# Retiming unit 2's normalisation and routing beats, moving its squares reduction to VectorE, new expert-piece rates, and new pacing of the result gathers on GpSimd

A Trainium2 kernel in raw Bass, reviewed for correctness before it was run.

## The reference

~~~python
import numpy as np
import jax
import jax.numpy as jnp
def _softmax(x, axis=-1):
    return jax.nn.softmax(x, axis=axis)
def _gelu(x):
    return jax.nn.gelu(x, approximate=True)
def _silu(x):
    return jax.nn.silu(x)
def _sigmoid(x):
    return jax.nn.sigmoid(x)
def _layernorm(x, axis=-1, eps=1e-05):
    m = jnp.mean(x, axis=axis, keepdims=True)
    v = jnp.var(x, axis=axis, keepdims=True)
    return (x - m) / jnp.sqrt(v + eps)
def _scatter_add(tgt, idx, src, axis=0):
    return tgt.at[idx].add(src)
def _segment_sum(src, seg, n):
    return jax.ops.segment_sum(src, seg, n)
kernel_name = 'mk_vit_tower_d1_tok_img256_r4_9300f0'
def setup_inputs(seed: int=0):
    np.random.seed(seed)
    _w = jnp.asarray
    def _rec_inputs():
        import jax
        import jax.numpy as jnp
        _rk = jax.random.key(seed)
        x = 7.22013e-05 + 1.00017 * jax.random.normal(jax.random.fold_in(_rk, 1), (4, 1, 1024, 64), jnp.float32)
        return x
    x = _rec_inputs()
    def _L0_tok_setup():
        import jax, jax.numpy as jnp
        import numpy as np
        T, D_IN, D_INT, D_OUT, B = (1024, 64, 64, 64, 8)
        key = jax.random.key(seed)
        ks = jax.random.split(key, 12)
        s_in = 1.0 / np.sqrt(D_IN)
        s_int = 1.0 / np.sqrt(D_INT)
        return {'x_batched': jax.random.normal(ks[0], (B, 1, T, D_IN), dtype=jnp.float32), 'd_gamma_batched': jax.random.uniform(ks[1], (T, T), dtype=jnp.float32), 'Wq': jax.random.uniform(ks[2], (D_IN, D_INT), jnp.float32, -s_in, s_in), 'bq': jax.random.uniform(ks[3], (D_INT,), jnp.float32, -s_in, s_in), 'Wk': jax.random.uniform(ks[4], (D_IN, D_INT), jnp.float32, -s_in, s_in), 'bk': jax.random.uniform(ks[5], (D_INT,), jnp.float32, -s_in, s_in), 'Wv': jax.random.uniform(ks[6], (D_IN, D_INT), jnp.float32, -s_in, s_in), 'bv': jax.random.uniform(ks[7], (D_INT,), jnp.float32, -s_in, s_in), 'Wo': jax.random.uniform(ks[8], (D_INT, D_OUT), jnp.float32, -s_int, s_int), 'bo': jax.random.uniform(ks[9], (D_OUT,), jnp.float32, -s_int, s_int), 'prelu_a': jnp.float32(0.25)}
    _L0_tok_all = _L0_tok_setup()
    _L0_tok_in = {k: v for k, v in _L0_tok_all.items() if k in ('d_gamma_batched', 'Wq', 'bq', 'Wk', 'bk', 'Wv', 'bv', 'Wo', 'bo', 'prelu_a')}
    del _L0_tok_all
    def _L0_attn_setup():
        import jax, jax.numpy as jnp
        import numpy as np
        from jax import lax
        def _scan_combine(c1, c2):
            a1, b1 = c1
            a2, b2 = c2
            return (a1 * a2, a2 * b1 + b2)
        key = jax.random.key(seed)
        ks = jax.random.split(key, 6)
        B, L, Cin, N, Cout = (4, 1024, 64, 128, 64)
        s = 0.02
        return {'x': jax.random.normal(ks[0], (B, L, Cin), dtype=jnp.float32), 'Wx': jax.random.normal(ks[1], (Cin, N), dtype=jnp.float32) * s, 'bx': jnp.zeros((N,), dtype=jnp.float32), 'Wbc': jax.random.normal(ks[2], (Cin, 2 * N), dtype=jnp.float32) * s, 'bbc': jnp.zeros((2 * N,), dtype=jnp.float32), 'Wd': jax.random.normal(ks[3], (Cin, N), dtype=jnp.float32) * s, 'bd': jnp.zeros((N,), dtype=jnp.float32), 'Wy': jax.random.normal(ks[4], (N, Cout), dtype=jnp.float32) * s, 'by': jnp.zeros((Cout,), dtype=jnp.float32)}
    _L0_attn_all = _L0_attn_setup()
    _L0_attn_in = {k: v for k, v in _L0_attn_all.items() if k in ('Wx', 'bx', 'Wbc', 'bbc', 'Wd', 'bd', 'Wy', 'by')}
    del _L0_attn_all
    def _L0_ffn_setup():
        import jax, jax.numpy as jnp
        import numpy as np
        D_MODEL = 64
        N_EXPERTS = 16
        HIDDEN = 128
        SCALE = 0.02
        key = jax.random.key(seed)
        ks = jax.random.split(key, 5)
        x = jax.random.normal(ks[0], (4, 2048, D_MODEL), dtype=jnp.float32)
        gate_w = jax.random.normal(ks[1], (D_MODEL, N_EXPERTS), dtype=jnp.float32) * SCALE
        gate_b = jnp.zeros((N_EXPERTS,), dtype=jnp.float32)
        w1 = jax.random.normal(ks[2], (N_EXPERTS, D_MODEL, HIDDEN), dtype=jnp.float32) * SCALE
        w2 = jax.random.normal(ks[3], (N_EXPERTS, D_MODEL, HIDDEN), dtype=jnp.float32) * SCALE
        w3 = jax.random.normal(ks[4], (N_EXPERTS, HIDDEN, D_MODEL), dtype=jnp.float32) * SCALE
        return {'x': x, 'gate_w': gate_w, 'gate_b': gate_b, 'w1': w1, 'w2': w2, 'w3': w3}
    _L0_ffn_all = _L0_ffn_setup()
    _L0_ffn_in = {k: v for k, v in _L0_ffn_all.items() if k in ('gate_w', 'gate_b', 'w1', 'w2', 'w3')}
    del _L0_ffn_all
    return {'x': x, 'L0_tok_d_gamma_batched': _L0_tok_in['d_gamma_batched'], 'L0_tok_Wq': _L0_tok_in['Wq'], 'L0_tok_bq': _L0_tok_in['bq'], 'L0_tok_Wk': _L0_tok_in['Wk'], 'L0_tok_bk': _L0_tok_in['bk'], 'L0_tok_Wv': _L0_tok_in['Wv'], 'L0_tok_bv': _L0_tok_in['bv'], 'L0_tok_Wo': _L0_tok_in['Wo'], 'L0_tok_bo': _L0_tok_in['bo'], 'L0_tok_prelu_a': _L0_tok_in['prelu_a'], 'L0_attn_Wx': _L0_attn_in['Wx'], 'L0_attn_bx': _L0_attn_in['bx'], 'L0_attn_Wbc': _L0_attn_in['Wbc'], 'L0_attn_bbc': _L0_attn_in['bbc'], 'L0_attn_Wd': _L0_attn_in['Wd'], 'L0_attn_bd': _L0_attn_in['bd'], 'L0_attn_Wy': _L0_attn_in['Wy'], 'L0_attn_by': _L0_attn_in['by'], 'L0_ffn_gate_w': _L0_ffn_in['gate_w'], 'L0_ffn_gate_b': _L0_ffn_in['gate_b'], 'L0_ffn_w1': _L0_ffn_in['w1'], 'L0_ffn_w2': _L0_ffn_in['w2'], 'L0_ffn_w3': _L0_ffn_in['w3']}
def reference(x, L0_tok_d_gamma_batched, L0_tok_Wq, L0_tok_bq, L0_tok_Wk, L0_tok_bk, L0_tok_Wv, L0_tok_bv, L0_tok_Wo, L0_tok_bo, L0_tok_prelu_a, L0_attn_Wx, L0_attn_bx, L0_attn_Wbc, L0_attn_bbc, L0_attn_Wd, L0_attn_bd, L0_attn_Wy, L0_attn_by, L0_ffn_gate_w, L0_ffn_gate_b, L0_ffn_w1, L0_ffn_w2, L0_ffn_w3):
    import jax
    import jax.numpy as jnp
    def _L0_tok_ref(x_batched, d_gamma_batched, Wq, bq, Wk, bk, Wv, bv, Wo, bo, prelu_a):
        import jax, jax.numpy as jnp
        import numpy as np
        T, D_IN, D_INT, D_OUT, B = (1024, 64, 64, 64, 8)
        x = x_batched.reshape(x_batched.shape[0], T, D_IN)
        q = x @ Wq + bq
        k = x @ Wk + bk
        v = x @ Wv + bv
        scores = jnp.einsum('btd,bsd->bts', q, k)
        retained = jnp.einsum('bts,bsd->btd', d_gamma_batched * scores, v)
        y = retained @ Wo + bo
        out = jnp.where(y >= 0, y, prelu_a * y)
        return out
    def _L0_attn_ref(x, Wx, bx, Wbc, bbc, Wd, bd, Wy, by):
        import jax, jax.numpy as jnp
        import numpy as np
        from jax import lax
        def _scan_combine(c1, c2):
            a1, b1 = c1
            a2, b2 = c2
            return (a1 * a2, a2 * b1 + b2)
        x_proj = x @ Wx + bx
        BC = x @ Wbc + bbc
        delta = x @ Wd + bd
        Bm, C = jnp.split(BC, 2, axis=-1)
        A_bar = jnp.exp(-jax.nn.softplus(delta))
        B_bar = (1.0 - A_bar) * Bm
        u = B_bar * x_proj
        _, h = lax.associative_scan(_scan_combine, (A_bar, u), axis=1)
        y = C * h
        return y @ Wy + by
    def _L0_ffn_ref(x, gate_w, gate_b, w1, w2, w3):
        import jax, jax.numpy as jnp
        import numpy as np
        D_MODEL = 64
        N_EXPERTS = 16
        HIDDEN = 128
        SCALE = 0.02
        n_experts = w1.shape[0]
        logits = jnp.einsum('bsd,de->bse', x, gate_w) + gate_b
        probs = jax.nn.softmax(logits, axis=-1)
        top_probs, top_idx = jax.lax.top_k(probs, 2)
        top_probs = top_probs / jnp.sum(top_probs, axis=-1, keepdims=True)
        dispatch = jnp.sum(jax.nn.one_hot(top_idx, n_experts, dtype=x.dtype) * top_probs[..., None], axis=-2)
        h1 = jnp.einsum('bsd,edh->bseh', x, w1)
        h2 = jnp.einsum('bsd,edh->bseh', x, w2)
        hidden = jax.nn.silu(h1) * h2
        expert_out = jnp.einsum('bseh,eho->bseo', hidden, w3)
        return jnp.einsum('bseo,bse->bso', expert_out, dispatch)
    h = _L0_tok_ref(x, L0_tok_d_gamma_batched, L0_tok_Wq, L0_tok_bq, L0_tok_Wk, L0_tok_bk, L0_tok_Wv, L0_tok_bv, L0_tok_Wo, L0_tok_bo, L0_tok_prelu_a)
    h = h + _L0_attn_ref(_layernorm(h, axis=-1), L0_attn_Wx, L0_attn_bx, L0_attn_Wbc, L0_attn_bbc, L0_attn_Wd, L0_attn_bd, L0_attn_Wy, L0_attn_by)
    h = h + _L0_ffn_ref(_layernorm(h, axis=-1), L0_ffn_gate_w, L0_ffn_gate_b, L0_ffn_w1, L0_ffn_w2, L0_ffn_w3)
    return h
_drawn_inputs = setup_inputs
def setup_inputs(seed=0):
    import zlib
    import numpy as np
    out = dict(_drawn_inputs(seed))
    spreads = {'L0_attn_bx': (0.0, 0.8),
     'L0_attn_bbc': (0.0, 0.8),
     'L0_attn_bd': (0.0, 2.0),
     'L0_attn_by': (0.0, 2.0),
     'L0_ffn_gate_b': (0.0, 2.0)}
    factors = {'L0_tok_bo': 42.662,
     'L0_attn_Wx': 8.0,
     'L0_attn_Wbc': 8.0,
     'L0_attn_Wd': 8.0,
     'L0_attn_Wy': 8.0,
     'L0_ffn_gate_w': 8.0,
     'L0_ffn_w1': 8.0,
     'L0_ffn_w2': 8.0,
     'L0_ffn_w3': 8.0}
    for name, (base, spread) in spreads.items():
        noise = np.random.default_rng([zlib.crc32(name.encode()), seed]).standard_normal(out[name].shape)
        drawn = base * np.exp(spread * noise) if base else spread * noise
        out[name] = jnp.asarray(drawn.astype(out[name].dtype))
    for name, factor in factors.items():
        out[name] = (out[name] * factor).astype(out[name].dtype)
    return out
~~~

## The kernel before

This version passed the check below.

Parts that the change does not touch are left out, as marked.

~~~python
from contextlib import ExitStack
import concourse.bass as bass
from concourse import mybir
F32 = mybir.dt.float32
BF16 = mybir.dt.bfloat16
I32 = mybir.dt.int32
ALU = mybir.AluOpType
ACT = mybir.ActivationFunctionType
AX_X = mybir.AxisListType.X
PE_ENGINE = mybir.EngineType.PE
SP_ENGINE = mybir.EngineType.SP
P = 128
NB, T, D = 4, 1024, 64
CH = 128
NE, HID = 16, 128
HALVES, UNITS = 2, 4
LAST = UNITS - 1
BH = NB // HALVES
CW = T // 2
JT = T // P
UT = BH * CW // P
TT = UT // BH
STEPS = JT
ALL_STEPS = UNITS * STEPS
DENSE_UNIT = 3
ROUTED_UNITS = (0, 1, 2)
PARTS = len(ROUTED_UNITS)
GB = 4
PAIRS = GB // 2
OWN = NE
OWN_GROUPS = OWN // GB
SHARED = 2 * UT
GROUPS = (OWN + SHARED) // GB
ROUTED = PARTS * GROUPS
def part_of(u):
    return ROUTED_UNITS.index(u)
def part_and_group(n):
    return divmod(n, GROUPS)
SHARED_NO = {n: i for i, n in enumerate(n for n in range(ROUTED) if part_and_group(n)[1] >= OWN_GROUPS)}
SHARED_AT = {i: n for n, i in SHARED_NO.items()}
DENSE = 2 * NE
ALL_GROUPS = ROUTED + DENSE
ALL_PAIRS = ALL_GROUPS // 2
EPS = 1e-5
LAST_TILES = 4
COMBINES = UT // LAST_TILES
D0, X0, B0, C0, SSMCOLS = 0, 128, 256, 384, 512
BK, BQ, BX, BB, BC, BD, PRELU, BO, BY, NVEC = 0, 1, 2, 3, 4, 5, 6, 7, 8, 9
NEG_A, NEG_BO, HALF_BD, NDER = 0, 1, 2, 3
VW, VB, VO, VCOLS = 0, 128, 256, 320
CG = P + 2 * NE
BEAT = {
    "relu": (1, 1), "sq1": (2, 2), "std1": (2, 4), "tanh_table": (6, 4), "turned": (4, 4), "tanh": (14, 6),
    "keep": (15, 11), "half": (21, 21), "sqrt_table": (14, 15), "sq2": (18, 18), "std2": (18, 18), "h": (20, 21),
    "center1": (2, 2), "turn": (5, 6), "d": (7, 7), "x": (8, 8), "b": (10, 12), "c": (12, 14), "out": (15, 16),
    "center2": (16, 17), "turn_h": (20, 19), "count": (24, 21), "owner_row": (27, 14), "prelu": (0, 0),
    "var1": (0, 3), "scale1": (5, 4), "xs": (9, 10), "bx": (11, 12), "scan0": (12, 14), "scan1": (12, 15),
    "read": (13, 15), "residual": (14, 15), "var2": (17, 18), "scale2": (18, 18), "rows2": (18, 1), "rows2_late": (20, 1),
    "logits": (19, 18), "mark0": (19, 19), "one0": (22, 19), "mark1": (22, 20), "one1": (22, 21), "place": (25, 24),
    "slots": (25, 24), "spread": (25, 27), "owners": (30, 35), "weights": (24, 22), "dispatch": (4, 22),
}
ROUTING = ("count", "owner_row", "place", "slots", "spread", "owners")
DENSE_WORK = ("dispatch",)
MIX_LAG = 1
MIX_BUFS = 3
PV_LAG = 3
UB = 2 * STEPS
BEATS = UNITS * UB - 2 + PV_LAG + max(last for _, last in BEAT.values()) + 1
FIRST_PROJ_BEAT = 2
PROJ1_BEATS = {5: "V", 7: "K0", 8: "Q0", 9: "K1", 10: "Q1"}
GATE_W_BEAT = 12
SLOT_BUFS = 3
ACT_BUFS = 4
WEIGHTS_AFTER = (-2, -2, -2, -2, 3, 3, 3, 6, 7, 7, 8, 8)
GIVEN_AFTER = 10
SPREAD_AFTER = {11: (0, 1, 2, 3, 4, 5, 6, 7)}
WEIGHS = {9: 3, 10: 3, 11: 3, 12: 2, 13: 2, 14: 2, 15: 1}
X_PAIR = 4
GIVEN_PAIRS = (5, 6)
FFN_BEAT = 62
FFN_RATES = (4, 0, 0, 1, 3, 0, 0, 0, 1, 0, 1, 0, 0, 1, 1, 2, 0, 1, 1, 1, 1, 2, 4, 0, 3, 0, 1)
POOL_ORDER = ("s0", "s1", "s2", "g0", "g1", "g2")
PIECES = 4
WEIGHT_BUFS = 8
RES_BUFS = 4
GIVEN_LOADS = 8
LEAD = 2
DENSE_RUNS = (0, 0, 0, 32)
FIRST_TURN = 18
def items():
    order, e = [], 0
    for r, n in enumerate(DENSE_RUNS):
        order += [("dense", k) for k in range(e, e + n)]
        e += n
        if r < PARTS:
            order += [("routed", g) for g in range(r * GROUPS, (r + 1) * GROUPS)]
    return order
ITEMS = items()
ROUTED_POS = [ITEMS.index(("routed", g)) for g in range(ROUTED)]
DENSE_POS = [ITEMS.index(("dense", k)) for k in range(DENSE)]
COMBINE_AFTER = (16, 17, 18, 20, 22, 25)
WARM = 30
def unit_end(u):
    return UB * (u + 1) - 2 + PV_LAG
def due(name, m):
    units = ROUTED_UNITS if name in ROUTING else (DENSE_UNIT,) if name in DENSE_WORK else range(UNITS)
    return [u for u in units if m - unit_end(u) == BEAT[name][u == LAST]]
def scores_at(m):
    step = m // 2 if m % 4 == 2 else (m + 1) // 2
    return [step] if m % 4 in (2, 3) and 0 < step < ALL_STEPS else []
def pv_at(m):
    step = 2 * (m // 4 - 1) + m % 4
    return [step] if m % 4 < 2 and 0 <= step < ALL_STEPS else []
def piece_at(n):
    return n // PIECES - LEAD, n % PIECES
def expert_pieces_at(m):
    k = m - FFN_BEAT
    if not 0 <= k < len(FFN_RATES):
        return []
    first = sum(FFN_RATES[:k])
    return [piece_at(i) for i in range(first, first + FFN_RATES[k])]
def routed_pair(i):
    kind, g = ITEMS[2 * i] if 0 <= i < ALL_PAIRS else ("", 0)
    return g // 2 if kind == "routed" else None
END_AT = tuple(DENSE_POS[(c + 1) * NE - 1] // 2 + 1 for c in range(2))
TURN_AT = (max(END_AT[0] + 1, FIRST_TURN), END_AT[1])
ADD_AT = (TURN_AT[0] + 1, TURN_AT[1])
EARLY_PIECES = sum(len(expert_pieces_at(m)) for m in range(BEATS))
def out_order():
    order = []
    routed = [(u, m) for u in ROUTED_UNITS for m in range(COMBINES)]
    for n in range(ALL_PAIRS + 2):
        order += [part for part, at in zip(routed, COMBINE_AFTER) if at == n]
        if n in ADD_AT:
            order.append((DENSE_UNIT, ADD_AT.index(n)))
    return order
OUT_ORDER = out_order()
def build_layer(nc, xT, dgT, wqk, vecs, wssm, wgate, rows, wvo, wy, w12, w3, out):
    with ExitStack() as ctx:
        def sb(name, shape, dt=F32):
            return ctx.enter_context(nc.sbuf_tensor(name, shape, dt))
        def sem(name):
            return ctx.enter_context(nc.semaphore(name))
        slots_dram = [nc.dram_tensor(f"slots{r}", [GROUPS * GB * P, D], F32).ap() for r in range(PARTS)]
        given_dram = nc.dram_tensor("given", [BH, NE, CW], F32).ap()
        results_dram = [nc.dram_tensor(f"results{r}", [GROUPS * GB * P, D], F32).ap() for r in range(PARTS)]
        xs = sb("xs", [P, HALVES, T])
        kq = sb("kq", [P, HALVES, 2, T])
        dg = sb("dg", [P, 2, JT, CW])
# ... lines 150 to 158 left out
        tnh = sb("tnh", [P, BH, CW])
        keep = sb("keep", [P, BH, CW])
        drive = sb("drive", [P, BH, CW])
        read = tnh
        state = sb("state", [P, BH, 2, CW])
        h = sb("h", [P, UNITS, UT, D])
        wqk_sb = sb("wqk_sb", [P, 2 * P])
        wssm_sb = sb("wssm_sb", [P, SSMCOLS])
# ... lines 167 to 180 left out
        ones_f = sb("ones_f", [P, 1])
        spare = sb("spare", [P, 4 * UNITS])
        ident = sb("ident", [P, P])
        before = sb("before", [P, P], BF16)
# ... lines 185 to 189 left out
        zeros = sb("zeros", [P, 256])
        logits = sb("logits", [P, UT, NE])
        best = sb("best", [P, 2, UT])
        top = sb("top", [P, 2, UT, NE])
# ... lines 194 to 204 left out
        owner_i = sb("owner_i", [1, PARTS * SHARED], I32)
        diff = sb("diff", [P, UNITS, UT])
        half_tanh = sb("half_tanh", [P, UNITS, UT])
        weight = sb("weight", [P, UNITS, UT, 2])
# ... lines 209 to 219 left out
        ring = ctx.enter_context(nc.psum_tensor("ring", [P, 4, CW], F32))
        acc = ctx.enter_context(nc.psum_tensor("acc", [P, CW], F32))
        side = ctx.enter_context(nc.psum_tensor("side", [P, 2, CW], F32))
        turn = ctx.enter_context(nc.psum_tensor("turn", [P, CW], F32))
# ... lines 224 to 292 left out
        def tiles(bank):
            return bank.rearrange("p (i d) -> p i d", d=D)
        def rows2(u):
            return n2[:, u % 2, :, 0:P]
        def row2(u, i):
# ... lines 298 to 300 left out
        KQ_ORDER = ("K0", "Q0", "K1", "Q1")
# ... lines 302 to 311 left out
        def _(sp):
# ... lines 313 to 352 left out
            def load_slots(i):
# ... lines 354 to 356 left out
                if i >= SLOT_BUFS:
                    sp.wait_ge(sturned, i - SLOT_BUFS + 1)
                sp.dma_start(slots[:, i % SLOT_BUFS, :, :],
                             slots_dram[r][g * GB * P:(g + 2) * GB * P, :]
                             .rearrange("(n p) c -> p n c", p=P)).then_inc(ld_slots[i % SLOT_BUFS], 16)
            def load_weights(k):
# ... lines 363 to 365 left out
                _, owner = nc.values_load_multi_w_load_instructions(
                    owner_i[0:1, k * GB:(k + 1) * GB], engines=[SP_ENGINE], min_val=0, max_val=NE - 1,
                    skip_runtime_bounds_check_because="the owner of a block is at most NE - 1")
                if k >= WEIGHT_BUFS:
                    sp.wait_ge(hid_done, ROUTED_POS[SHARED_AT[k - WEIGHT_BUFS]] + 1)
                for j in range(GB):
                    sp.dma_start(w12_shared[rows_b(j % 2), k % WEIGHT_BUFS, j // 2, :],
                                 w12[bass.ds(owner[j] * D, D), :]).then_inc(ld_shared[k % WEIGHT_BUFS], 16)
            for k in range(len(SHARED_NO)):
                if WEIGHTS_AFTER[k] < 0:
                    load_weights(k)
            for n in range(ROUTED // 2):
# ... lines 378 to 380 left out
                for i in SPREAD_AFTER.get(n, ()):
                    spread_given(i)
                for k in range(len(SHARED_NO)):
                    if WEIGHTS_AFTER[k] == n:
                        load_weights(k)
# ... lines 386 to 392 left out
            for u, m in OUT_ORDER:
# ... lines 394 to 398 left out
                for b in range(BH):
                    out_tiles(u, m * LAST_TILES, LAST_TILES, b)
            sp.wait_ge(out_done, 16 * BH * len(OUT_ORDER))
        @block.gpsimd
        def _(pool):
            n = [0]
            def link(ins):
                n[0] += 1
                ins.then_inc(consts_pool, 1)
                pool.wait_ge(consts_pool, n[0])
            link(pool.memset(ones_f[:, :], 1.0))
            link(pool.memset(ones[:, :], 1.0))
            link(pool.memset(wv[:, :], 0.0))
            link(pool.memset(zeros[:, :], 0.0))
            link(pool.memset(ident[:, :], 0.0))
            link(pool.affine_select(out=ident[:, :], in_=ident[:, :], compare_op=ALU.not_equal, fill=1.0,
                                    base=0, pattern=[[-1, P]], channel_multiplier=1))
            link(pool.memset(center_m[:, :], 0.0))
            link(pool.memset(center_m[0:D, 0:D], -1.0 / D))
            link(pool.memset(center_m[D:P, D:P], -1.0 / D))
            link(pool.tensor_tensor(center_m[:, :], center_m[:, :], ident[:, :], ALU.add))
            link(pool.affine_select(out=before[:, :], in_=ones[:, :], compare_op=ALU.is_gt, fill=0.0,
                                    base=0, pattern=[[1, P]], channel_multiplier=-1))
            link(pool.memset(eps[:, :], EPS))
            link(pool.memset(ones16[:, :], 1.0))
            link(pool.memset(first_slot[:, :], 0.0))
            link(pool.memset(chosen[:, UT, :], 0.0))
            link(pool.iota(iota_i[:, :], [[-1, NE]], NE, 0))
            link(pool.tensor_copy(rank_of[:, :], iota_i[:, :]))
            link(pool.iota(iota_i[:, :], [[P, NE]], 0, P))
            pool.tensor_copy(block_at[:, :], iota_i[0:SHARED, :]).then_inc(consts, 1)
            def scatter(u):
                r = part_of(u)
                pool.wait_ge(zeroed, 16 * PARTS)
                pool.wait_ge(norm_done[1], u + 1)
                pool.wait_ge(slot_done, r + 1)
                for i in range(UT):
                    if i == UT // 2:
                        pool.wait_ge(scattered[r], 16 * UT)
                    for k in range(2):
                        pool.indirect_dma_start(
                            out=slots_dram[r], out_offset=bass.IndirectOffsetOnAxis(ap=slot_i[:, r, k, i:i + 1], axis=0),
                            in_=row2(u, i), in_offset=None).then_inc(scattered[r], 16)
            def gather(u):
                r = part_of(u)
                for i in range(RES_BUFS):
                    pool.wait_ge(stored[i], 16 * ((r + 1) * GROUPS // 2 // RES_BUFS))
                for i in range(UT):
                    if i == UT // 2:
                        pool.wait_ge(gathered[r * COMBINES], 16 * UT)
                    for k in range(2):
                        pool.indirect_dma_start(
                            out=back_v[:, r, i, k, :], out_offset=None, in_=results_dram[r],
                            in_offset=bass.IndirectOffsetOnAxis(ap=slot_i[:, r, k, i:i + 1], axis=0)
                        ).then_inc(gathered[r * COMBINES + i // LAST_TILES], 16)
            for name in POOL_ORDER:
                u = int(name[1])
                if name[0] == "s":
                    scatter(u)
                else:
                    gather(u)
        @block.scalar
        def _(s):
            def take_kq(hh, name):
                n = 4 * hh + KQ_ORDER.index(name)
                s.wait_ge(kq_proj, n + 1)
                col = BK if name[0] == "K" else BQ
                s.activation(kq_part(hh, name), kq_bank(hh, name), ACT.Identity, bias=vec[:, col:col + 1]).then_inc(kq_done, 1)
            def relus(u):
                s.wait_ge(pv_done, (u + 1) * STEPS)
                if u >= 1:
                    s.wait_ge(c_done, u)
                if u >= 2:
                    s.wait_ge(h2_done, u - 1)
                s.activation(hT[:, u % 2, :], acc[:, :], ACT.Relu, bias=vec[:, BO:BO + 1]).then_inc(relu_done, 1)
                s.activation(relu_neg[:, :], acc[:, :], ACT.Relu, scale=-1.0, bias=der[:, NEG_BO:NEG_BO + 1]).then_inc(relu_done, 1)
            def norm_squares(which, u):
                s.wait_ge(cen_done[which], u + 1)
                if which == 0 and u >= 1:
                    s.wait_ge(var_done[1], u)
                if which == 1:
                    s.wait_ge(var_done[0], u + 1)
                if which == 1:
                    s.wait_ge(raw_taken, u + 1)
                if u == LAST:
                    rows_ = rows2(u) if which else turn[:, :].rearrange("p (t c) -> p t c", c=P)
                    s.activation(squares[:, :, :].rearrange("p (t b) d -> p t (b d)", b=BH), rows_, ACT.Square).then_inc(squared[which], 1)
                    return
                for i in range(UT):
                    row_i = row2(u, i) if which else turn[:, i * D:(i + 1) * D]
                    last = s.activation(squares[:, i, :], row_i, ACT.Square, accum_out=stats[:, which, 0, i:i + 1])
                last.then_inc(var_done[which], 1)
            def take_raw(u):
                s.wait_ge(cen_done[1], u + 1)
                if u >= 2:
                    s.wait_ge(scattered[part_of(u - 2)], 16 * 2 * UT)
                s.activation(n2[:, u % 2].rearrange("p (k t) c -> p k t c", k=2), cg_tiles(), ACT.Copy).then_inc(raw_taken, 1)
            def norm_std(which, u):
                s.wait_ge(var_done[which], u + 1)
                s.activation(stats[:, which, 1, :], stats[:, which, 0, :], ACT.Sqrt, scale=1.0 / D,
                             bias=eps[:, 0:1]).then_inc(std_done[which], 1)
            def scale_rows(u):
                s.wait_ge(scale_done, u + 1)
                s.wait_ge(raw_taken, u + 1)
                for i in range(UT):
                    last = s.activation(row2(u, i), row2(u, i), ACT.Copy, scale=stats[:, 1, 2, i:i + 1])
                last.then_inc(norm_done[1], 1)
            def load_table(u, n, func):
                s.activation(spare[:, 4 * u + n:4 * u + n + 1], eps[:, :], func)
            def take_turned(u):
                s.wait_ge(turned, u + 1)
                s.activation(nT[:, :], turn[:, :], ACT.Copy).then_inc(nT_done, 1)
            def take_d(u):
# ... lines 512 to 518 left out
            def take_keep(u):
                s.activation(keep[:, :, :], tnh[:, :, :], ACT.Copy, scale=-0.5, bias=0.5).then_inc(keep_done, 1)
            def take_h(u):
                s.wait_ge(h2_done, u + 1)
# ... lines 523 to 554 left out
            def expert_piece(i, piece):
                if piece == 0 and routed_pair(i + 1) is not None:
                    take_slots(routed_pair(i + 1))
                if piece in (1, 2) and 0 <= i < ALL_PAIRS:
                    silus(2 * i + piece - 1)
                if piece == 1 and i == X_PAIR:
                    take_x(DENSE_UNIT)
                if piece == 1 and i in GIVEN_PAIRS:
                    take_given(GIVEN_PAIRS.index(i))
                if piece == 3:
# ... lines 565 to 576 left out
            s.wait_ge(consts, 1)
            for m in range(BEATS):
                if m in PROJ1_BEATS and PROJ1_BEATS[m] != "V":
                    take_kq(1, PROJ1_BEATS[m])
                for u in due("h", m):
# ... lines 582 to 619 left out
        def _(pe):
# ... lines 621 to 691 left out
            def turn_norm(u):
                pe.wait_ge(norm_done[0], u + 1)
                rows_ = n1[:, :, :].rearrange("p (t b) d -> p t (b d)", b=BH)
                for t in range(TT):
                    mm = pe.transpose(turn[:, t * P:(t + 1) * P], rows_[:, t, :], ident[:, :])
                mm.then_inc(turned, 1)
            def product(col, done):
                for b in range(BH):
# ... lines 700 to 719 left out
            def ssm_out(u):
# ... lines 721 to 723 left out
                mm.then_inc(wy_done, 1)
            def center2(u):
                pe.wait_ge(hT2_done, u + 1)
                for t in range(TT):
                    mm = pe.matmul(side[:, t // 2, t % 2 * CG:(t % 2 + 1) * CG], hT[:, u % 2, t * P:(t + 1) * P], cg[:, :],
                                   start=True, stop=True)
                mm.then_inc(cen_done[1], 1)
            def turn_h(u):
                pe.wait_ge(raw_taken, u + 1)
                for t in range(TT):
                    mm = pe.transpose(side[:, 1, t * P:(t + 1) * P], hT[:, u % 2, t * P:(t + 1) * P], ident[:, :])
                mm.then_inc(h2_done, 1)
            def count(u):
                r = part_of(u)
                pe.wait_ge(chosen_done, r + 1)
# ... lines 739 to 751 left out
            def owner_rows(u):
# ... lines 753 to 758 left out
                pe.matmul(owner_bank(u), owner_col[0:SHARED, :], ident[0:SHARED, 0:SHARED],
                          start=True, stop=True).then_inc(owner_row, 1)
            owner = {}
            turn_free = [(nT_done, UNITS)]
            def turn_slots(i):
                if i == 0:
                    pe.wait_ge(mixed_done, ALL_STEPS - 1)
                if i == 1:
                    pe.wait_ge(relu_done, 2 * UNITS)
                pe.wait_ge(ld_slots[i % SLOT_BUFS], 16 * (i // SLOT_BUFS + 1))
                if i >= 2:
# ... lines 770 to 824 left out
            def turn_given(b):
                pe.wait_ge(dispatch_done, 1)
                if b == 0:
                    pe.wait_ge(h_done, UNITS)
                else:
                    pe.wait_ge(nT2_done, 1)
# ... lines 831 to 863 left out
            def expert_piece(i, piece):
                if piece in (0, 1) and 0 <= i < ALL_PAIRS:
# ... lines 866 to 869 left out
                    else:
                        hidden_dense(p)
                if piece == 0 and i == X_PAIR:
                    turn_x(DENSE_UNIT)
                if piece == 0 and i in GIVEN_PAIRS:
                    turn_given(GIVEN_PAIRS.index(i))
                if piece == 2 and 1 <= i <= ALL_PAIRS:
                    for p in (2 * i - 2, 2 * i - 1):
                        (result if ITEMS[p][0] == "routed" else result_dense)(p)
# ... lines 879 to 891 left out
            scores(0)
            for m in range(BEATS):
                for step in scores_at(m):
                    scores(step)
# ... lines 896 to 908 left out
                if m == GATE_W_BEAT:
                    pe.wait_ge(ld_small, 64)
                    pe.wait_ge(kq_done, 6)
                    pe.matmul(side[:, 0, 0:2 * NE], center_m[:, :], wgate_sb[:, :], start=True, stop=True).then_inc(cg_done, 1)
                for u in due("count", m):
                    count(u)
                for u in due("owner_row", m):
                    owner_rows(u)
                for u in due("center2", m):
                    center2(u)
                for u in due("turn_h", m):
                    turn_h(u)
                for u in due("center1", m):
                    center1(u)
# ... lines 923 to 939 left out
        def _(dve):
            steps = [0]
            def link(ins):
                steps[0] += 1
                ins.then_inc(dve_step, 1)
                dve.wait_ge(dve_step, steps[0])
            def row_of(r, n):
                return r[:, :].unsqueeze(1).broadcast_to([P, n, r.shape[1]])
            def take_v(hh, c):
                dve.wait_ge(v_proj, 2 * hh + c + 1)
                dve.tensor_tensor(v[:, hh, c * JT // 2:(c + 1) * JT // 2].rearrange("p j b d -> p (j b) d"),
                                  tiles(v_bank(hh, c)), row_of(row_v, JT), ALU.add).then_inc(v_done, 1)
            def mix(step):
                u, j = divmod(step, STEPS)
                if u < 2 and j % 2 == 0:
                    dve.wait_ge(load_of_dg(u, j), 16)
                dve.wait_ge(scores_done, step + 1)
                if step >= MIX_BUFS:
                    dve.wait_ge(pv_done, step - MIX_BUFS + 1)
                r = 2 * (step % 2)
                dve.tensor_tensor(mixed[:, step % MIX_BUFS], ring[:, r:r + 2, :],
                                  dg[:, u % 2, j, :].unsqueeze(1).broadcast_to([P, BH, CW]), ALU.mult).then_inc(mixed_done, 1)
            def prelu(u):
                dve.wait_ge(relu_done, 2 * u + 2)
                dve.scalar_tensor_tensor(out=hT[:, u % 2, :], in0=relu_neg[:, :], scalar=der[:, NEG_A:NEG_A + 1],
                                         in1=hT[:, u % 2, :], op0=ALU.mult, op1=ALU.add).then_inc(prelu_done, 1)
            def norm_var(which, u):
                dve.wait_ge(squared[which], 1)
                dve.tensor_reduce(stats[:, which, 0, :], squares[:, :, :], AX_X, ALU.add).then_inc(var_done[which], 1)
            def norm_scale(which, u):
                dve.wait_ge(std_done[which], u + 1)
                if which == 1:
                    if u >= 1:
                        dve.wait_ge(norm_done[1], u)
                    dve.reciprocal(stats[:, 1, 2, :], stats[:, 1, 1, :]).then_inc(scale_done, 1)
                    if u == LAST:
                        dve.wait_ge(scale_done, u + 1)
                        dve.wait_ge(raw_taken, u + 1)
                        rows_ = rows2(u).rearrange("p t (b d) -> p t b d", b=BH)
                        scale = stats[:, 1, 2, :].rearrange("p (t b) -> p t b", b=BH).unsqueeze(3).broadcast_to([P, TT, BH, D])
                        dve.tensor_tensor(rows_, rows_, scale, ALU.mult).then_inc(norm_done[1], 1)
                    return
                link(dve.reciprocal(stats[:, 0, 2, :], stats[:, 0, 1, :]))
                if u >= 1:
                    dve.wait_ge(turned, u)
                dve.tensor_tensor(n1[:, :, :], tiles(turn[:, :]), stats[:, 0, 2, :].unsqueeze(2).broadcast_to([P, UT, D]),
                                  ALU.mult).then_inc(norm_done[0], 1)
            def ssm_xs(u):
                dve.wait_ge(x_done, u + 1)
                dve.wait_ge(sig_done, u + 1)
                dve.scalar_tensor_tensor(out=drive[:, :, :], in0=side[:, :, :], scalar=vec[:, BX:BX + 1], in1=drive[:, :, :],
                                         op0=ALU.add, op1=ALU.mult).then_inc(xs_done, 1)
            def ssm_bx(u):
                dve.wait_ge(b_done, u + 1)
                dve.wait_ge(xs_done, u + 1)
                dve.scalar_tensor_tensor(out=drive[:, :, :], in0=side[:, :, :], scalar=vec[:, BB:BB + 1], in1=drive[:, :, :],
                                         op0=ALU.add, op1=ALU.mult).then_inc(bx_done, 1)
            def ssm_scan(u, b):
# ... lines 998 to 1001 left out
                start = 0.0 if u % 2 == 0 else state[:, b, 0, CW - 1:CW]
                dve.tensor_tensor_scan(state[:, b, u % 2, :], keep[:, b, :], drive[:, b, :], start,
                                       ALU.mult, ALU.add).then_inc(scan_done, 1)
            def ssm_read(u):
                dve.wait_ge(c_done, u + 1)
                dve.wait_ge(scan_done, 2 * u + 2)
                dve.scalar_tensor_tensor(out=read[:, :, :], in0=side[:, :, :], scalar=vec[:, BC:BC + 1],
                                         in1=state[:, :, u % 2, :], op0=ALU.add, op1=ALU.mult).then_inc(read_done, 1)
            def residual(u):
                dve.wait_ge(wy_done, u + 1)
                dve.scalar_tensor_tensor(out=hT[:, u % 2, :], in0=side[:, 0, :], scalar=vec[:, BY:BY + 1], in1=hT[:, u % 2, :],
                                         op0=ALU.add, op1=ALU.add).then_inc(hT2_done, 1)
            def take_logits(u):
                dve.wait_ge(raw_taken, u + 1)
                dve.wait_ge(scale_done, u + 1)
                scale = stats[:, 1, 2, :].rearrange("p (t b) -> p t b", b=BH).unsqueeze(3).broadcast_to([P, TT, BH, NE])
                link(dve.tensor_tensor(logits[:, :, :].rearrange("p (t b) e -> p t b e", b=BH), raw_logits(u), scale, ALU.mult))
                dve.tensor_tensor(logits[:, :, :], logits[:, :, :], row_of(row, UT), ALU.add).then_inc(logits_done, 1)
            full = [P, UT, NE]
            def choose_marks(u, k):
                if k == 0:
                    dve.wait_ge(logits_done, u + 1)
                link(dve.tensor_reduce(best[:, k], logits[:, :, :], AX_X, ALU.max))
                link(dve.tensor_tensor(mark[:, :, :], logits[:, :, :], best[:, k].unsqueeze(2).broadcast_to(full), ALU.is_equal))
                link(dve.tensor_tensor(mark[:, :, :], mark[:, :, :], rank_of[:, :].unsqueeze(1).broadcast_to(full), ALU.mult))
            def choose_one(u, k):
                link(dve.tensor_reduce(r_b[:, k], mark[:, :, :], AX_X, ALU.max))
                link(dve.tensor_tensor(top[:, k], mark[:, :, :], r_b[:, k].unsqueeze(2).broadcast_to(full), ALU.is_equal))
                if k == 0:
                    link(dve.scalar_tensor_tensor(out=logits[:, :, :], in0=top[:, 0], scalar=-3e38, in1=logits[:, :, :],
                                                  op0=ALU.mult, op1=ALU.add))
                    return
# ... lines 1034 to 1037 left out
                dve.tensor_tensor(diff[:, u], best[:, 0], best[:, 1], ALU.subtract).then_inc(diff_done, 1)
            def place(u):
                n = UT * NE
                dve.wait_ge(count_done, part_of(u) + 1)
                ranks = count_bank(u)[:, 0:n].rearrange("p (i e) -> p i e", e=NE)
                link(dve.tensor_scalar(n_int[:, :], count_bank(u)[:, n:n + NE], 1.0, float(P - 1), ALU.max, ALU.add))
                link(dve.tensor_scalar(n_int[:, :], n_int[:, :], -P, None, ALU.bitwise_and))
                link(dve.tensor_tensor_scan(first_slot[:, 1:NE], ones16[:, 1:NE], n_int[:, 0:NE - 1], 0.0, ALU.mult, ALU.add))
# ... lines 1046 to 1049 left out
            def give_slots(u):
# ... lines 1051 to 1055 left out
                dve.scalar_tensor_tensor(out=slot_i[:, r], in0=r_b[:, :, :], scalar=float(P), in1=slot_f[:, :, :],
                                         op0=ALU.mult, op1=ALU.add).then_inc(slot_done, 1)
            def spread(u):
                r = part_of(u)
                link(dve.tensor_tensor(is_past[:, :], first_slot[0:SHARED, :], block_at[:, :], ALU.is_le))
                if r >= 1:
                    dve.wait_ge(owner_row, r)
                dve.tensor_reduce(owner_col[:, :], is_past[:, :], AX_X, ALU.add).then_inc(spread_done, 1)
            def owners(u):
                r = part_of(u)
                dve.wait_ge(owner_row, r + 1)
                of_part = owner_i[:, r * SHARED:(r + 1) * SHARED]
                link(dve.tensor_scalar(of_part, owner_bank(u), -1.0, None, ALU.add))
                dve.tensor_scalar(of_part, of_part, NE - 1, None, ALU.bitwise_and).then_inc(owner_done, 1)
            def weights(u):
                dve.wait_ge(half_done, u + 1)
                for k in range(2):
# ... lines 1073 to 1079 left out
            def dispatches(u):
                for k in range(2):
                    link(dve.tensor_tensor(dispatch[:, k], top[:, k], weight[:, u, :, k].unsqueeze(2).broadcast_to(full), ALU.mult))
                dve.tensor_tensor(dispatch[:, 0], dispatch[:, 0], dispatch[:, 1], ALU.add).then_inc(dispatch_done, 1)
            def weigh(e):
                dve.wait_ge(ld_given[e // (NE // GIVEN_LOADS)], 16 * BH)
# ... lines 1086 to 1092 left out
            def expert_piece(i, piece):
                if piece in (0, 1):
                    first = sum(n for at, n in WEIGHS.items() if at < i)
                    middle, last = first + (WEIGHS.get(i, 0) + 1) // 2, first + WEIGHS.get(i, 0)
                    for e in range(middle, last) if piece else range(first, middle):
                        weigh(e)
                if piece in (2, 3) and 0 <= i < ALL_PAIRS:
                    gated(2 * i + piece - 2)
                if piece == 1:
                    for c, at in enumerate(COMBINE_AFTER):
                        if at == i:
                            combine(*divmod(c, COMBINES))
                if piece == 3 and i in ADD_AT:
                    add_sum(ADD_AT.index(i))
            def combine(r, m):
                u = ROUTED_UNITS[r]
                i = slice(m * LAST_TILES, (m + 1) * LAST_TILES)
                dve.wait_ge(gathered[r * COMBINES + m], 16 * 2 * LAST_TILES)
                dve.wait_ge(h_done, u + 1)
                got = back_v[:, r, i]
# ... lines 1113 to 1123 left out
            dve.tensor_copy(row_v[:, :], acc[:, D:2 * D]).then_inc(wv_done, 1)
            dve.wait_ge(wv_done, 3)
            take_v(0, 0)
            dve.wait_ge(consts, 1)
            for m in range(BEATS):
                if m >= MIX_LAG and (m - MIX_LAG) % 2 == 0 and m - MIX_LAG < 2 * ALL_STEPS:
                    mix((m - MIX_LAG) // 2)
                if m == FIRST_PROJ_BEAT:
                    take_v(0, 1)
                if m in PROJ1_BEATS and PROJ1_BEATS[m] == "V":
                    take_v(1, 0)
                    take_v(1, 1)
                if m == GATE_W_BEAT:
                    dve.wait_ge(cg_done, 1)
                    dve.tensor_copy(gate_w[:, :], side[:, 0, 0:2 * NE]).then_inc(gate_w_done, 1)
                for u in due("place", m):
                    place(u)
                for u in due("slots", m):
                    give_slots(u)
                for u in due("spread", m):
                    spread(u)
                for u in due("owners", m):
                    owners(u)
                for u in due("weights", m):
                    weights(u)
                for u in due("dispatch", m):
                    dispatches(u)
                if LAST in due("var2", m):
                    norm_var(1, LAST)
                for u in due("scale2", m):
                    norm_scale(1, u)
                for u in due("logits", m):
                    take_logits(u)
                for k in range(2):
                    for u in due(f"mark{k}", m):
                        choose_marks(u, k)
                    for u in due(f"one{k}", m):
                        choose_one(u, k)
                for u in due("prelu", m):
                    prelu(u)
                if LAST in due("var1", m):
                    norm_var(0, LAST)
                for u in due("scale1", m):
                    norm_scale(0, u)
                for u in due("xs", m):
                    ssm_xs(u)
                for u in due("bx", m):
                    ssm_bx(u)
                for b in range(BH):
                    for u in due(f"scan{b}", m):
                        ssm_scan(u, b)
                for u in due("read", m):
                    ssm_read(u)
                for u in due("residual", m):
                    residual(u)
                for n, piece in expert_pieces_at(m):
                    expert_piece(n, piece)
            for piece_no in range(EARLY_PIECES, (LEAD + ALL_PAIRS + 2) * PIECES):
                expert_piece(*piece_at(piece_no))
def kernel(**inputs):
# ... lines 1184 to 1212 left out
    args = [nc.dram_tensor(k, m.shape, mybir.dt.from_np(m.dtype), kind="ExternalInput").ap() for k, m in arrays.items()]
    out = nc.dram_tensor("out", (NB, T, D), F32, kind="ExternalOutput").ap()
# ... lines 1215 to 1218 left out
~~~

## The change

The version gives the last routed unit (unit 2) its own beats, so its routing work fits around the last unit's attention and state-space chain and around expert pieces that now start earlier. Unit 2's second normalisation squares all its rows in one ScalarE instruction and sums them on VectorE, as the last unit already did. The result gathers no longer stop once for the whole first half. GpSimd instead issues each tile of the second half as earlier gathers finish, so the queue stays full. The combines move to slightly later pairs to match.

~~~diff
--- before.py
+++ after.py
@@ -49,24 +49,24 @@
 NEG_A, NEG_BO, HALF_BD, NDER = 0, 1, 2, 3
 VW, VB, VO, VCOLS = 0, 128, 256, 320
 CG = P + 2 * NE
 BEAT = {
-    "relu": (1, 1), "sq1": (2, 2), "std1": (2, 4), "tanh_table": (6, 4), "turned": (4, 4), "tanh": (14, 6),
-    "keep": (15, 11), "half": (21, 21), "sqrt_table": (14, 15), "sq2": (18, 18), "std2": (18, 18), "h": (20, 21),
+    "relu": (1, 1), "sq1": (2, 2), "std1": (2, 4), "tanh_table": (6, 4), "turned": (4, 5), "tanh": (14, 6),
+    "keep": (15, 11), "half": (21, 21, 27), "sqrt_table": (14, 15), "sq2": (18, 18), "std2": (18, 18, 19), "h": (20, 21),
     "center1": (2, 2), "turn": (5, 6), "d": (7, 7), "x": (8, 8), "b": (10, 12), "c": (12, 14), "out": (15, 16),
-    "center2": (16, 17), "turn_h": (20, 19), "count": (24, 21), "owner_row": (27, 14), "prelu": (0, 0),
-    "var1": (0, 3), "scale1": (5, 4), "xs": (9, 10), "bx": (11, 12), "scan0": (12, 14), "scan1": (12, 15),
-    "read": (13, 15), "residual": (14, 15), "var2": (17, 18), "scale2": (18, 18), "rows2": (18, 1), "rows2_late": (20, 1),
-    "logits": (19, 18), "mark0": (19, 19), "one0": (22, 19), "mark1": (22, 20), "one1": (22, 21), "place": (25, 24),
-    "slots": (25, 24), "spread": (25, 27), "owners": (30, 35), "weights": (24, 22), "dispatch": (4, 22),
+    "center2": (16, 17), "turn_h": (20, 19, 19), "count": (24, 21, 25), "owner_row": (27, 14, 35), "prelu": (0, 0),
+    "var1": (0, 2), "scale1": (5, 4), "xs": (9, 10), "bx": (11, 12), "scan0": (12, 14), "scan1": (12, 15),
+    "read": (13, 15), "residual": (14, 15), "var2": (17, 18, 18), "scale2": (18, 18, 19), "rows2": (18, 1), "rows2_late": (20, 1, 28),
+    "logits": (19, 18, 21), "mark0": (19, 19, 21), "one0": (22, 19, 21), "mark1": (22, 20, 22), "one1": (22, 21, 22), "place": (25, 24, 27),
+    "slots": (25, 24, 32), "spread": (25, 27, 33), "owners": (30, 35, 35), "weights": (24, 22, 30), "dispatch": (4, 22),
 }
 ROUTING = ("count", "owner_row", "place", "slots", "spread", "owners")
 DENSE_WORK = ("dispatch",)
 MIX_LAG = 1
 MIX_BUFS = 3
 PV_LAG = 3
 UB = 2 * STEPS
-BEATS = UNITS * UB - 2 + PV_LAG + max(last for _, last in BEAT.values()) + 1
+BEATS = UNITS * UB - 2 + PV_LAG + max(at[1] for at in BEAT.values()) + 1
 FIRST_PROJ_BEAT = 2
 PROJ1_BEATS = {5: "V", 7: "K0", 8: "Q0", 9: "K1", 10: "Q1"}
 GATE_W_BEAT = 12
 SLOT_BUFS = 3
@@ -77,9 +77,9 @@
 WEIGHS = {9: 3, 10: 3, 11: 3, 12: 2, 13: 2, 14: 2, 15: 1}
 X_PAIR = 4
 GIVEN_PAIRS = (5, 6)
 FFN_BEAT = 62
-FFN_RATES = (4, 0, 0, 1, 3, 0, 0, 0, 1, 0, 1, 0, 0, 1, 1, 2, 0, 1, 1, 1, 1, 2, 4, 0, 3, 0, 1)
+FFN_RATES = (4, 0, 0, 1, 3, 0, 0, 1, 2, 0, 2, 0, 1, 0, 0, 0, 1, 1, 2, 0, 1, 1, 4, 0, 3, 0, 1)
 POOL_ORDER = ("s0", "s1", "s2", "g0", "g1", "g2")
 PIECES = 4
 WEIGHT_BUFS = 8
 RES_BUFS = 4
@@ -97,15 +97,20 @@
     return order
 ITEMS = items()
 ROUTED_POS = [ITEMS.index(("routed", g)) for g in range(ROUTED)]
 DENSE_POS = [ITEMS.index(("dense", k)) for k in range(DENSE)]
-COMBINE_AFTER = (16, 17, 18, 20, 22, 25)
+COMBINE_AFTER = (16, 17, 18, 21, 24, 26)
 WARM = 30
 def unit_end(u):
     return UB * (u + 1) - 2 + PV_LAG
+def beat_of(name, u):
+    at = BEAT[name]
+    return at[1] if u == LAST else at[2] if u == LAST - 1 and len(at) > 2 else at[0]
+def whole_squares(which, u):
+    return u == LAST or (which == 1 and u == LAST - 1)
 def due(name, m):
     units = ROUTED_UNITS if name in ROUTING else (DENSE_UNIT,) if name in DENSE_WORK else range(UNITS)
-    return [u for u in units if m - unit_end(u) == BEAT[name][u == LAST]]
+    return [u for u in units if m - unit_end(u) == beat_of(name, u)]
 def scores_at(m):
     step = m // 2 if m % 4 == 2 else (m + 1) // 2
     return [step] if m % 4 in (2, 3) and 0 < step < ALL_STEPS else []
 def pv_at(m):
@@ -443,10 +448,10 @@
                 r = part_of(u)
                 for i in range(RES_BUFS):
                     pool.wait_ge(stored[i], 16 * ((r + 1) * GROUPS // 2 // RES_BUFS))
                 for i in range(UT):
-                    if i == UT // 2:
-                        pool.wait_ge(gathered[r * COMBINES], 16 * UT)
+                    if i >= UT // 2:
+                        pool.wait_ge(gathered[r * COMBINES], 32 * (i - UT // 2 + 1))
                     for k in range(2):
                         pool.indirect_dma_start(
                             out=back_v[:, r, i, k, :], out_offset=None, in_=results_dram[r],
                             in_offset=bass.IndirectOffsetOnAxis(ap=slot_i[:, r, k, i:i + 1], axis=0)
@@ -479,9 +484,9 @@
                 if which == 1:
                     s.wait_ge(var_done[0], u + 1)
                 if which == 1:
                     s.wait_ge(raw_taken, u + 1)
-                if u == LAST:
+                if whole_squares(which, u):
                     rows_ = rows2(u) if which else turn[:, :].rearrange("p (t c) -> p t c", c=P)
                     s.activation(squares[:, :, :].rearrange("p (t b) d -> p t (b d)", b=BH), rows_, ACT.Square).then_inc(squared[which], 1)
                     return
                 for i in range(UT):
@@ -963,9 +968,9 @@
                 dve.wait_ge(relu_done, 2 * u + 2)
                 dve.scalar_tensor_tensor(out=hT[:, u % 2, :], in0=relu_neg[:, :], scalar=der[:, NEG_A:NEG_A + 1],
                                          in1=hT[:, u % 2, :], op0=ALU.mult, op1=ALU.add).then_inc(prelu_done, 1)
             def norm_var(which, u):
-                dve.wait_ge(squared[which], 1)
+                dve.wait_ge(squared[which], sum(whole_squares(which, v) for v in range(u + 1)))
                 dve.tensor_reduce(stats[:, which, 0, :], squares[:, :, :], AX_X, ALU.add).then_inc(var_done[which], 1)
             def norm_scale(which, u):
                 dve.wait_ge(std_done[which], u + 1)
                 if which == 1:
@@ -1147,10 +1152,11 @@
                 for u in due("weights", m):
                     weights(u)
                 for u in due("dispatch", m):
                     dispatches(u)
-                if LAST in due("var2", m):
-                    norm_var(1, LAST)
+                for u in due("var2", m):
+                    if whole_squares(1, u):
+                        norm_var(1, u)
                 for u in due("scale2", m):
                     norm_scale(1, u)
                 for u in due("logits", m):
                     take_logits(u)
~~~

## The check

The check is the build for the chip, then a run in the instruction-level simulator with its race detector on. The run must end, and the outputs must be finite and agree with the reference within bounds. The ways it can end:

A. it passes
B. a data race: two accesses to the same memory (SBUF, PSUM or DRAM) that nothing orders, a PSUM bank conflict among them
C. a semaphore race: a wait that different increments can meet, or an increment or clear that is not ordered with a wait and can change what the wait sees
D. deadlock or hang: instructions wait on each other for ever, whether the build finds the cycle, the simulator stops, or the run times out
E. NaN or inf turns up in an output or on the way
F. wrong values: finite, but they differ from the reference by more than the check allows
G. a read of memory that was never written or still holds another tile's data, or an access out of bounds
H. the build refuses the kernel: no space, an operand or instruction that the hardware rules do not allow, or a check of the builder such as low-precision accumulation
I. the chip stops the program with an error

## The review, before the run

**Beat tables.** `unit_end` gives 17, 33, 49 and 65. The third entries put unit 2 at these beats:
- `var2` 67, `std2`, `scale2` and `turn_h` 68, `logits` 70, `count` 74, `place` and `half` 76.
- `rows2_late` 77, `weights` 79, `slots` 81, `spread` 82, `owner_row` and `owners` 84.

`BEATS` stays 101. Both `FFN_RATES` lists sum to 28, so `EARLY_PIECES` is unchanged.

**`squares` and `squared[1]`.** Whole squares now happen for units 2 and 3 in norm 2. The new wait gives 1 for unit 2 and 2 for unit 3; norm 1 still waits for 1. `squares` is reused safely. ScalarE's LAST `sq1` waits for `var_done[1]` at 3, which now comes from VectorE after it has read `squares`. `sq2` of LAST waits for `var_done[0]` at 4. Both of beat 67's squares were already due in that beat with the same wait, so `sq2` must precede `sq1` on ScalarE. VectorE's code runs `var2` before `var1`. No cycle.

**`stats`.** VectorE's new write of `stats[:, 1, 0]` for unit 2 follows its own wait on `std_done[1]` at 2. That wait covers ScalarE's earlier read. `norm_scale(1, LAST)` waits for `norm_done[1]` at 3, so the late `scale_rows(2)` at beat 77 is protected.

**Routing buffers.** `logits`, `top` and `r_b` of unit 2 are last needed at beat 81. LAST overwrites them from beat 83 on the same engine. `spread` (82) precedes `owner_row` and `owners` (84), and neither waits for LAST work that sits behind it.

**Expert pieces.** Pair 0 moves to beats 69, 70, 70 and 72. ScalarE's `take_turned` at 70 waits for the transpose on TensorE at 71, which needs only VectorE's `scale1` at 69. The hidden products ahead of it appear to need, among other things, the ring, which `mix` last reads at beat 63.

The bank choices of `count`, `owner_rows` and the results are not shown. `owner_row` now falls after the first results (78), which leaves some risk of a bank conflict or a cycle. The updatable `turn_free` suggests the order is tracked.

**Output order.** `COMBINE_AFTER` up to 26 lies inside the 30 rounds. SP's `OUT_ORDER` derives from the same tuple.

**Gather pacing: least trust.** `UT` is 8, and `LAST_TILES` is 4. Tiles 0 to 3 issue eight indirect DMAs, all on `gathered[r * COMBINES]`, 16 each, 128 in all. The old wait at tile 4 was `16 * UT` = 128, which only all eight completions can meet.

The new `pool.wait_ge(gathered[r * COMBINES], 32 * (i - UT // 2 + 1))` asks for 32, 64, 96 and 128. At the first wait all eight DMAs are already in flight, and any two completions, or a mixture of per-engine increments from more of them, reach 32. Nothing orders the eight. The waits at 64 and 96 have the same fault; only 128 is determinate.

The Trainium skill's DMA page says that two DMAs in flight on one semaphore can fill each other's count, and that one queue does not order completions.

The data itself is safe: `combine` waits for the full `16 * 2 * LAST_TILES`, and later gathers write other tiles of `back_v`. So values would be right, but the wait does not identify its increments, which a race detector can reject. The rest of the kernel avoids this form: `ld_slots` and `ld_shared` have one semaphore per buffer, `ld_given` one per load, and `scattered[r]` is awaited only at everything issued so far. The remaining doubt is whether the detector treats one GpSimd queue as completing in order.

**Other classes.** Shapes of `rows2(2)` and `squares` match LAST's existing use. No new tile, dtype or index appears, and numerics change only in summation order.

Chances: A 0.22, B 0.07, C 0.58, D 0.08, E 0.01, F 0.01, G 0.01, H 0.01, I 0.01.

Forecast: C

## The result

The version failed with a semaphore race.

~~~text
SemaphoreRace: Pool (I-838) waits for semaphore $199 gathered0 >= 32, which can be met by Pool (I-814) (incremented it to 16), Pool (I-817) (incremented it to 32) and also by Pool (I-832) (incremented it to 112), Pool (I-835) (incremented it to 128): on hardware the wait may pass after either.
~~~

## The repair

A later version passed the same check. Against the failing version:

~~~diff
--- before.py
+++ after.py
@@ -443,20 +443,20 @@
                     for k in range(2):
                         pool.indirect_dma_start(
                             out=slots_dram[r], out_offset=bass.IndirectOffsetOnAxis(ap=slot_i[:, r, k, i:i + 1], axis=0),
                             in_=row2(u, i), in_offset=None).then_inc(scattered[r], 16)
             def gather(u):
                 r = part_of(u)
                 for i in range(RES_BUFS):
                     pool.wait_ge(stored[i], 16 * ((r + 1) * GROUPS // 2 // RES_BUFS))
                 for i in range(UT):
-                    if i >= UT // 2:
-                        pool.wait_ge(gathered[r * COMBINES], 32 * (i - UT // 2 + 1))
+                    if i == UT - 2:
+                        pool.wait_ge(gathered[r * COMBINES], 16 * UT)
                     for k in range(2):
                         pool.indirect_dma_start(
                             out=back_v[:, r, i, k, :], out_offset=None, in_=results_dram[r],
                             in_offset=bass.IndirectOffsetOnAxis(ap=slot_i[:, r, k, i:i + 1], axis=0)
                         ).then_inc(gathered[r * COMBINES + i // LAST_TILES], 16)
             for name in POOL_ORDER:
                 u = int(name[1])
                 if name[0] == "s":
                     scatter(u)
~~~

## Why

The fault is in `gather`, in the lines `if i >= UT // 2:` and `pool.wait_ge(gathered[r * COMBINES], 32 * (i - UT // 2 + 1))`.

The constants give `UT` = 2 * 512 / 128 = 8, `LAST_TILES` = 4 and `COMBINES` = 2. Tiles 0 to 3 issue two indirect DMAs each with no wait between them. All eight end in `.then_inc(gathered[r * COMBINES + i // LAST_TILES], 16)` with `i // LAST_TILES` = 0. For part 0 that is `gathered0`, which ends at 8 * 16 = 128.

At tile 4 the new code waits for 32 * (4 - 4 + 1) = 32. All eight DMAs have been issued by then, and nothing orders their completions. If they finish in issue order, the first two take the count to 16 and 32. If others finish earlier, those others supply the 32.

The message shows this. I-814 and I-817 raise the semaphore to 16 and 32. I-832 and I-835, which take it to 112 and 128 in the simulated order, can meet the same wait. From I-814 to I-835 in steps of three there is room for exactly eight DMAs, which agrees with the count.

The waits at tiles 5 and 6, for 64 and 96, have the same form. The wait for 128 at tile 7 does not, because it needs every increment. Only the first wait is reported, so the other two are an inference from the code.

The earlier version had one wait, `pool.wait_ge(gathered[r * COMBINES], 16 * UT)`, at tile 4. Its 128 was the sum of everything issued on that semaphore, so only all eight completions could meet it.

The repair restores that threshold and places it at `if i == UT - 2:`, which is tile 6. By then the semaphore has still received only the eight DMAs of tiles 0 to 3, since tiles 4 and 5 increment `gathered[r * COMBINES + 1]`. So 128 again means that all eight have completed. This is a cure and not a silencing: the ambiguous thresholds are gone. What it gives up is the rolling pace. Up to twelve gathers of one part may now be unfinished before the one stop.

The repair changes nothing else. `BEAT`, `beat_of`, `whole_squares`, `FFN_RATES`, `COMBINE_AFTER` and the new `norm_var` wait are as in the failing version, and the repaired version passes. They have nothing to do with the fault.

The evidence does not settle what limit the wait in `gather` protects. No shown line on GpSimd reads `back_v` after it, so it appears to bound the number of gathers in flight.

## On a chip

The ambiguity is real on a chip: the Trainium skill's DMA page says that each DMA's 16 increments arrive separately, and that DMAs in flight on one semaphore can fill each other's count, so 32 could be reached with none of the eight gathers complete. From the shown code no wrong value follows, because `combine` waits for the full `16 * 2 * LAST_TILES` and each gather writes its own slice of `back_v`. The harm would be a looser bound on the gathers in flight (up to fourteen of one part unfinished before the wait for 128, by count of the code), and nothing shown says whether that hurts.

## The review in hindsight

The review was right in both letter and place. The deciding step was to count what had already been issued when the wait runs: "At the first wait all eight DMAs are already in flight", followed by "Nothing orders the eight." It also compared the old threshold of 128, which needs all eight completions, with the new 32, 64 and 96, and kept 128 apart as determinate.

It also separated the semaphore question from the data question by quoting the full count in `combine`, which kept it from calling this a data race.

Its remaining doubt was whether the detector treats one GpSimd queue as completing in order. The message closes that: it counts I-832 and I-835 as able to meet a wait that I-814 and I-817 meet in issue order. The suspicions about the retimed beats and the bank choices came to nothing, since the repaired version keeps those beats and passes.

## What to carry to other kernels

When a change turns a wait for everything issued on a DMA semaphore into waits for part of it, list every DMA already issued on that semaphore at that point. If the threshold is below their total and no earlier wait has already covered it, different completions can meet it, even when all of them come from one queue.
To pace DMAs, wait for the full sum issued so far on that semaphore, as the repair does, or give each group in flight its own semaphore, as the Trainium skill's DMA page advises for each slot in flight, and wait for that group's full sum.
A wait that guards no data can still fail the check, so pacing waits need the same count as waits that protect a read.
